# A change to a kernel

A Trainium2 kernel in raw Bass. Each change is traced through the code before it is run; then its result is given, and at the end why.

## The inputs

From the reference program:

~~~python
kernel_name = 'mk_hybrid_d1_jaxref_r4_1ec242'
~~~

The reference program's inputs, by name, type and shape:

~~~text
L0_attn_a_x: float32 [16, 512, 256]
L0_attn_a_w_qkv: float32 [256, 768]
L0_attn_a_b_qkv: float32 [768]
L0_attn_a_w_out: float32 [256, 256]
L0_attn_a_b_out: float32 [256]
L0_attn_b_Wq: float32 [256, 512]
L0_attn_b_bq: float32 [512]
L0_attn_b_Wk: float32 [256, 512]
L0_attn_b_bk: float32 [512]
L0_attn_b_Wv: float32 [256, 512]
L0_attn_b_bv: float32 [512]
L0_attn_b_Wg: float32 [256, 512]
L0_attn_b_bg: float32 [512]
L0_attn_b_Wo: float32 [512, 256]
L0_attn_b_bo: float32 [256]
L0_ffn_Wg: float32 [16, 256]
L0_ffn_bias_corr: float32 [16]
L0_ffn_W1: float32 [16, 128, 256]
L0_ffn_W2: float32 [16, 256, 128]
L0_ffn_Ws1: float32 [256, 256]
L0_ffn_Ws2: float32 [256, 256]
~~~

## The kernel

This version passes the check below. Parts that the changes do not touch are left out, as marked.

~~~python
from contextlib import ExitStack
import concourse.bass as bass
from concourse import mybir
P = 128
F32 = mybir.dt.float32
F32R = mybir.dt.float32r
BF16 = mybir.dt.bfloat16
ALU = mybir.AluOpType
ACT = mybir.ActivationFunctionType
AX = mybir.AxisListType
H = 256
KT = H // P
SEQ = 512
TB = SEQ // P
# ... lines 15 to 32 left out
def seq_rows(eng, dram, s):
    row = s * SEQ if isinstance(s, int) else eng.snap(s * SEQ)
    return dram[bass.ds(row, SEQ), :].rearrange("(b p) h -> p b h", p=P)
def row_broadcast(vec):
    return vec.partition_broadcast(P)
I32 = mybir.dt.int32
U32 = mybir.dt.uint32
EXPERTS, GROUPS, TOP_GROUPS, TOP_K, SCALE = 16, 4, 2, 4, 2.5
NE = EXPERTS + 2
PER_GROUP = EXPERTS // GROUPS
WE = 2 * H
# ... lines 44 to 57 stand in the diff
QT = HEADS // HT
PAIR = 2 * DH
PT = HT // 2
# ... lines 61 to 92 left out
    before = []
# ... lines 94 to 97 left out
def phase_a(nc, x_in, x_out, w_qkv, b_qkv, w_out, b_out, nseq):
    UNITS = units_of_scores()
    NU = len(UNITS)
# ... lines 101 to 110 left out
    FRONT = [use for _, use in timed]
# ... lines 112 to 118 left out
    NFA, NFD = sum(by_act), NF - sum(by_act)
    at = {use: i for i, use in enumerate(FRONT)}
# ... lines 121 to 124 left out
    TAIL = [("N", 0), ("N", 1), ("C", 0), ("N", 2), ("N", 3), ("C", 1), ("O", 0), ("O", 1)]
# ... lines 126 to 130 left out
    with ExitStack() as ctx:
        def sb(name, shape, dt=F32):
            return ctx.enter_context(nc.sbuf_tensor("a_" + name, shape, dt))
# ... lines 134 to 175 left out
        FB = ctx.enter_context(nc.psum_tensor("a_FB", [P, 3, 512], F32))
        PV = ctx.enter_context(nc.psum_tensor("a_PV", [P, 512], F32))
        TL = ctx.enter_context(nc.psum_tensor("a_TL", [P, 512], F32))
        w_loaded, w_ready = sem("w_loaded"), sem("w_ready")
# ... lines 180 to 199 left out
        p_done = sem("p_done")
# ... lines 201 to 207 left out
        C_AT = [TAIL.index(("C", t)) for t in range(2)]
# ... lines 209 to 219 left out
        with nc.Block() as block:
# ... lines 221 to 231 left out
            def _(sp):
# ... lines 233 to 239 left out
                def m_rows(s, g):
                    src, h0, h1 = (mTg, 0, GLOBAL) if g == 0 else (mTl, GLOBAL, HEADS)
                    last = 2 * t_last[0] + 1 if g == 0 else 2 * NU - 1
                    made = in_register(sp, ev(s, NFD, dve_no[mt_at[g]]))
                    used = in_register(sp, ev(s - 1, 2 * NU, last))
# ... lines 245 to 415 left out
            def _(dve):
# ... lines 417 to 524 left out
                def body(s, par, tail, core, front):
                    for u in range(NU):
# ... lines 527 to 538 left out
                        if isinstance(s, int) and s == -1 and u == WEIGHTS_SLOT:
                            dve.wait_ge(w_ready, 14)
                            for name, parts in (("kh", (1, 1, 0)), ("kl", (0, 0, 1)), ("qh", (1, 0, 1)), ("ql", (0, 1, 0))):
                                for i, used in enumerate(parts):
                                    nc.vector.tensor_copy(sel[name][:, :, i], sel0[:, :, i] if used else selz[:]).then_inc(dve_ready, 1)
# ... lines 544 to 546 left out
                            nc.vector.tensor_tensor(wl[:], wraw[:], wh[:].bitcast(F32), ALU.subtract).then_inc(dve_ready, 1)
                            nc.vector.tensor_tensor(wol[:], oraw[:], woh[:].bitcast(F32), ALU.subtract).then_inc(dve_ready, 1)
# ... lines 549 to 564 left out
            def _(pe):
# ... lines 566 to 671 left out
                def body(s, par, tail, core, front):
                    for u in range(NU):
# ... lines 674 to 689 left out
                        for i in LATE_AT.get(u, ()) if tail else ():
                            tail_use(s - 1, i)
                        if u not in PE_FIRST:
# ... lines 693 to 705 stand in the diff
            return ctx.enter_context(nc.sbuf_tensor(tag + name, shape, dt))
        def ps(name, shape):
            return ctx.enter_context(nc.psum_tensor(tag + name, shape, F32))
# ... lines 709 to 711 left out
        ident, zeros = sb("ident", [P, P]), sb("zeros", [P, H])
        ones, before = sb("ones", [P, P], BF16), sb("before", [P, P], BF16)
        tri4 = sb("tri4", [P, GROUPS, GROUPS])
        tri16 = sb("tri16", [P, EXPERTS, EXPERTS])
        iota_e, iota_t, regs0 = sb("iota_e", [P, EXPERTS]), sb("iota_t", [P, TILES_UP]), sb("regs0", [P, EXPERTS])
# ... lines 717 to 723 stand in the diff
        xT = sb("xT", [P, KT, SEQ])
        sc = sb("sc", [P, 2, TB, EXPERTS])
        choice = sb("choice", [P, TB, EXPERTS])
# ... lines 727 to 730 left out
        top, topi, topf = sb("top", [P, TB, 8]), sb("topi", [P, TB, 8], U32), sb("topf", [P, TB, TOP_K])
# ... lines 732 to 735 left out
        posq, posp = sb("posq", [P, TB, EXPERTS]), sb("posp", [P, TB, TOP_K, EXPERTS])
        relu, g = sb("relu", [P, SEQ]), sb("g", [P, 2, SEQ])
# ... lines 738 to 747 stand in the diff
        r, ge = sb("r", [P, SEQ]), sb("ge", [P, 2, SEQ])
        ye = sb("ye", [P, 2, STEP, H])
        yg, cb = sb("yg", [P, YG, TOP_K, H]), sb("cb", [P, 2, TB, H])
# ... lines 751 to 760 stand in the diff
        xg_loaded = [sem("xg_loaded%d" % i) for i in range(XG)]
        ye_stored = [sem("ye_stored%d" % i) for i in range(2)]
        gathered = [sem("gathered%d" % i) for i in range(YG)]
        cb_loaded, o_stored = [sem("cb_loaded%d" % i) for i in range(2)], [sem("o_stored%d" % i) for i in range(2)]
        NCONST = 13
        def used(sem, ring, i):
            return sem[i % ring], 16 * (i // ring + 1)
        USES = ("T0", "T1", "X", "L", "Z0", "Z1", "Y0", "Y1")
        def bank(j, kind):
            return (len(USES) * j + USES.index(kind)) % 3
        def bank_free(pe, j, kind):
            i = len(USES) * j + USES.index(kind) - 3
            if i < 0 or (i == USES.index("X")):
# ... lines 774 to 777 left out
            elif kind == "X":
                pe.wait_ge(pos_done, j)
            elif kind == "L":
                pe.wait_ge(ex_done, j + 1)
            elif kind in ("Z0", "Z1"):
                pe.wait_ge(relu_done, 2 * j + 1 + (kind == "Z1"))
            else:
                pe.wait_ge(base_done, 2 * j + 1 + (kind == "Y1"))
        def rows(dram, s):
            return dram[s * SEQ:(s + 1) * SEQ, :].rearrange("(b p) h -> p b h", p=P)
        with nc.Block() as block:
            @block.sync
            def _(sp):
                def load_x(s):
                    if s >= XIN:
                        sp.wait_ge(*used(b_stored, XIN, s - XIN))
                    sp.dma_start(xin[:, s % XIN], rows(x_in, s)).then_inc(x_loaded[s % XIN], 16)
# ... lines 795 to 816 stand in the diff
                    n, u = v // NSTEP, v % NSTEP
                    sp.dma_start(made[n][u * STEP * P:(u + 1) * STEP * P, :].rearrange("(b p) h -> p b h", p=P), ye[:, v % 2]
                                 ).then_inc(ye_stored[v % 2], 16)
                def load_base(s):
                    sp.wait_ge(*used(b_stored, XIN, s))
                    if s >= 2:
                        sp.wait_ge(*used(o_stored, 2, s - 2))
                    sp.dma_start(cb[:, s % 2], rows(base_d, s)).then_inc(cb_loaded[s % 2], 16)
                def store_out(s):
                    sp.wait_ge(c_step, PICKS * (s + 1))
                    sp.dma_start(rows(x_out, s), cb[:, s % 2]).then_inc(o_stored[s % 2], 16)
                load_x(0)
                sp.dma_start(wg[:], w_gate.rearrange("(k p) e -> p k e", p=P)).then_inc(g_loaded, 16)
                sp.dma_start(bias[:], row_broadcast(bias_corr)).then_inc(g_loaded, 16)
                sp.dma_start(wexp[:, EXPERTS:], w_exp[:, EXPERTS:]).then_inc(sw_loaded, 16)
# ... lines 832 to 844 stand in the diff
                        store_tiles(v - 1)
                    if e == 2 and 0 <= j - 1 < nseq:
                        store_base(j - 1)
                    if 0 <= w < PER_SEQ * nseq and w % PER_SEQ == 0:
                        load_base(w // PER_SEQ)
                    if 0 <= w - 6 < PER_SEQ * nseq and (w - 6) % PER_SEQ == 0:
                        store_out((w - 6) // PER_SEQ)
                for i in range(2):
# ... lines 853 to 868 stand in the diff
                            out=slots[s // BATCH][:, :], out_offset=bass.IndirectOffsetOnAxis(ap=picks[:, i:i + 1], axis=0),
                            in_=xn[:, s % XN, b, :], in_offset=None).then_inc(scattered[s % XN], 16)
                def gather(s, b):
                    if b == 0 and s % BATCH == 0:
                        for i in range(2):
                            pool.wait_ge(ye_stored[i], 16 * (NSTEP // 2) * (s // BATCH + 1))
                    if s:
                        pool.wait_ge(c_step, PICKS * (s - 1) + TOP_K * (b + 1))
                    for k in range(TOP_K):
# ... lines 878 to 884 stand in the diff
                nc.gpsimd.memset(tri16[:], 1.0).then_inc(const, 1)
                nc.gpsimd.memset(ones[:], 1.0).then_inc(const, 1)
                nc.gpsimd.memset(zeros[:], 0.0).then_inc(const, 1)
                pool.wait_ge(const, 6)
                nc.gpsimd.affine_select(out=ident[:], in_=ident[:], compare_op=ALU.not_equal, fill=1.0,
                                        base=0, pattern=[[-1, P]], channel_multiplier=1).then_inc(const, 1)
                nc.gpsimd.affine_select(out=before[:], in_=before[:], compare_op=ALU.is_gt, fill=0.0,
                                        base=0, pattern=[[1, P]], channel_multiplier=-1).then_inc(const, 1)
                nc.gpsimd.affine_select(out=tri4[:], in_=tri4[:], compare_op=ALU.is_gt, fill=0.0, base=0,
                                        pattern=[[1, GROUPS], [-1, GROUPS]], channel_multiplier=0).then_inc(const, 1)
                nc.gpsimd.affine_select(out=tri16[:], in_=tri16[:], compare_op=ALU.is_ge, fill=0.0, base=0,
                                        pattern=[[1, EXPERTS], [-1, EXPERTS]], channel_multiplier=0).then_inc(const, 1)
                nc.gpsimd.iota(iota_e[:], [[1, EXPERTS]], base=0, channel_multiplier=0,
                               allow_small_or_imprecise_dtypes=True).then_inc(const, 1)
                nc.gpsimd.iota(iota_t[:], [[1, TILES_UP]], base=0, channel_multiplier=0,
                               allow_small_or_imprecise_dtypes=True).then_inc(const, 1)
# ... lines 901 to 917 stand in the diff
            def _(act):
                def logs(s):
# ... lines 920 to 923 left out
                def turned(s):
                    for k in range(KT):
                        act.wait_ge(t_done, KT * s + k + 1)
                        if s:
                            act.wait_ge(z_done, 2 * s)
                        nc.scalar.copy(xT[:, k], FB[:, bank(s, "T%d" % k)]).then_inc(xt_done, 1)
                def logits(s):
                    act.wait_ge(l_done, s + 1)
                    if s >= 2:
                        act.wait_ge(pos_done, s - 1)
                    nc.scalar.activation(sc[:, s % 2], FB[:, bank(s, "L"), 0:TB * EXPERTS].rearrange("p (b e) -> p b e", b=TB),
                                         ACT.Exp, scale=-1.0).then_inc(ex_done, 1)
                def shared(s, k):
                    act.wait_ge(z_done, 2 * s + k + 1)
                    if 2 * s + k:
                        act.wait_ge(g_done, 2 * s + k)
                    nc.scalar.activation(relu[:], FB[:, bank(s, "Z%d" % k)], ACT.Relu).then_inc(relu_done, 1)
                    act.wait_ge(relu_done, 2 * s + k + 1)
                    if s:
                        act.wait_ge(y_done, 2 * s)
# ... lines 944 to 950 stand in the diff
                        nc.scalar.copy(wt[:, v % WT, i], wexp[:].rearrange("p e n -> p (e n)")[:, bass.ds(at, WE)]
                                       ).then_inc(wt_act, 1)
                def tile_in(v):
                    act.wait_ge(te_done, KT * v + 1)
                    if v >= 2:
                        act.wait_ge(ze_done, v - 1)
                    nc.scalar.copy(xe[:, v % 2, 0], XT[:, 0]).then_inc(xa_done, 1)
                def tile_relu(v):
                    act.wait_ge(ze_done, v + 1)
                    if v:
                        act.wait_ge(ge_done, v)
                    nc.scalar.activation(r[:], Z[:], ACT.Relu).then_inc(re_done, 1)
                def tile_out(v):
                    act.wait_ge(ye_done, v + 1)
                    if v >= 2:
                        act.wait_ge(*used(ye_stored, 2, v - 2))
                    nc.scalar.copy(ye[:, v % 2, 0:2], Y[:, 0].rearrange("p (b h) -> p b h", b=2)).then_inc(ya_done, 1)
                nc.scalar.preload_act_table_set("natural_log_exp_and_others")
                logs(0)
# ... lines 970 to 992 stand in the diff
            def _(dve):
                n = 0
                def step(ins):
                    nonlocal n
                    ins.then_inc(d_step, 1)
                    n += 1
                def seen():
                    dve.wait_ge(d_step, n)
                def moments(s):
                    dve.wait_ge(*used(x_loaded, XIN, s))
                    for b in range(TB):
                        step(nc.vector.bn_stats(stats[:, b, :], xin[:, s % XIN, b, :]))
# ... lines 1005 to 1009 left out
                def normalise(s):
# ... lines 1011 to 1019 left out
                    if s >= XN:
                        dve.wait_ge(scattered[s % XN], 16 * PICKS * (s // XN))
# ... lines 1022 to 1025 left out
                def groups(s):
                    q = sc[:, s % 2]
                    dve.wait_ge(ex_done, s + 1)
                    step(nc.vector.tensor_scalar(q, q, 1.0, None, ALU.add))
                    seen()
                    step(nc.vector.reciprocal(q, q))
                    seen()
                    step(nc.vector.tensor_tensor(choice[:], q, bias[:].unsqueeze(1).to_broadcast([P, TB, EXPERTS]),
                                                 ALU.add))
                    seen()
                    v = choice[:].rearrange("p b (g q t) -> p (b g) q t", g=GROUPS, t=2)
                    step(nc.vector.tensor_tensor(pair_hi[:], v[:, :, :, 0], v[:, :, :, 1], ALU.max))
                    step(nc.vector.tensor_tensor(pair_lo[:], v[:, :, :, 0], v[:, :, :, 1], ALU.min))
                    seen()
                    step(nc.vector.tensor_tensor(g1[:], pair_hi[:, :, 0], pair_hi[:, :, 1], ALU.max))
                    step(nc.vector.tensor_tensor(g2[:], pair_hi[:, :, 0], pair_hi[:, :, 1], ALU.min))
                    step(nc.vector.tensor_tensor(g3[:], pair_lo[:, :, 0], pair_lo[:, :, 1], ALU.max))
                    seen()
                    step(nc.vector.tensor_tensor(g2[:], g2[:], g3[:], ALU.max))
                    seen()
                    step(nc.vector.tensor_tensor(g1[:], g1[:], g2[:], ALU.add))
                    seen()
                    gb = g1[:].rearrange("p (b g) -> p b g", b=TB)
                    mine = gb.unsqueeze(3).to_broadcast([P, TB, GROUPS, GROUPS])
                    other = gb.unsqueeze(2).to_broadcast([P, TB, GROUPS, GROUPS])
                    t4 = tri4[:].unsqueeze(1).to_broadcast([P, TB, GROUPS, GROUPS])
                    step(nc.vector.tensor_tensor(gcmp[:], other, mine, ALU.is_gt))
                    step(nc.vector.tensor_tensor(geq[:], other, mine, ALU.is_equal))
                    seen()
                    step(nc.vector.tensor_tensor(geq[:], geq[:], t4, ALU.mult))
                    seen()
                    step(nc.vector.tensor_tensor(gcmp[:], gcmp[:], geq[:], ALU.add))
                    seen()
                    step(nc.vector.tensor_reduce(gsel[:].rearrange("p (b g) -> p b g", b=TB), gcmp[:], AX.X, ALU.add))
                    seen()
                    step(nc.vector.tensor_scalar(gsel[:], gsel[:], TOP_GROUPS - 0.5, None, ALU.is_lt))
                    seen()
                def choose(s):
# ... lines 1064 to 1082 left out
                    if s:
                        dve.wait_ge(p_done, s)
                    with nc.allow_low_precision(reason="zeros and ones"):
                        nc.vector.tensor_reduce(chosen[:], oh[:].rearrange("p b k e -> p b e k"), AX.X, ALU.add
                                                ).then_inc(m_done, 1)
                def weigh(s):
# ... lines 1089 to 1099 left out
                    step(nc.vector.scalar_tensor_tensor(
                        out=wall[:, s * PICKS:(s + 1) * PICKS].rearrange("p (b k) -> p b k", b=TB), in0=tw[:], scalar=SCALE,
                        in1=wsum[:].unsqueeze(2).to_broadcast([P, TB, TOP_K]), op0=ALU.mult, op1=ALU.mult))
                def shared(s):
                    for k in range(2):
                        dve.wait_ge(y_done, 2 * s + k + 1)
                        xr = xin[:, s % XIN, 2 * k:2 * k + 2, :]
                        nc.vector.tensor_tensor(xr, FB[:, bank(s, "Y%d" % k)].rearrange("p (b h) -> p b h", b=2), xr, ALU.add
                                                ).then_inc(base_done, 1)
                def place(s):
                    dve.wait_ge(p_done, s + 1)
                    ranks = FB[:, bank(s + 1, "X")]
                    start = cnt if s % BATCH else regs0
# ... lines 1113 to 1128 stand in the diff
                    seen()
                    step(nc.vector.tensor_scalar(cti[:], cti[:], 7, None, ALU.arith_shift_right))
                    seen()
                    step(nc.vector.tensor_copy(nt[:], cti[:]))
# ... lines 1133 to 1173 stand in the diff
                        dve.wait_ge(ze_done, v - 1)
                    nc.vector.tensor_copy(xe[:, v % 2, 1], XT[:, 1]).then_inc(xd_done, 1)
                def tile_square(v):
                    dve.wait_ge(re_done, v + 1)
                    if v >= 2:
                        dve.wait_ge(ye_done, v - 1)
                    nc.vector.tensor_tensor(ge[:, v % 2], r[:], r[:], ALU.mult).then_inc(ge_done, 1)
                def tile_out(v):
                    dve.wait_ge(ye_done, v + 1)
                    if v >= 2:
                        dve.wait_ge(*used(ye_stored, 2, v - 2))
                    nc.vector.tensor_copy(ye[:, v % 2, 2:4], Y[:, 1].rearrange("p (b h) -> p b h", b=2)).then_inc(yd_done, 1)
                def combine(s, b):
                    dve.wait_ge(gathered[b], 16 * TOP_K * (s + 1))
                    if b == 0:
                        dve.wait_ge(*used(cb_loaded, 2, s))
                    for k in range(TOP_K):
                        i = s * PICKS + b * TOP_K + k
                        if k:
                            dve.wait_ge(c_step, i)
                        nc.vector.scalar_tensor_tensor(out=cb[:, s % 2, b, :], in0=yg[:, b, k, :], scalar=wall[:, i:i + 1],
                                                       in1=cb[:, s % 2, b, :], op0=ALU.mult, op1=ALU.add).then_inc(c_step, 1)
                dve.wait_ge(const, NCONST)
                dve.wait_ge(g_loaded, 32)
                moments(0)
                normalise(0)
# ... lines 1200 to 1229 stand in the diff
                    pe.wait_ge(ln_done, s + 1)
                    for k in range(KT):
                        dst = FB[:, bank(s, "T%d" % k)]
                        bank_free(pe, s, "T%d" % k)
                        for b in range(TB):
                            ins = pe.transpose(dst[:, b * P:(b + 1) * P], xn[:, s % XN, b, k * P:(k + 1) * P], ident[:])
                        ins.then_inc(t_done, 1)
                def prefix(s):
                    pe.wait_ge(m_done, s + 1)
                    bank_free(pe, s + 1, "X")
                    dst = FB[:, bank(s + 1, "X")]
# ... lines 1241 to 1247 left out
                    ins.then_inc(p_done, 1)
                def logits(s):
                    pe.wait_ge(xt_done, KT * (s + 1))
                    bank_free(pe, s, "L")
                    dst = FB[:, bank(s, "L")]
                    for b in range(TB):
                        for k in range(KT):
                            ins = pe.matmul(dst[:, b * EXPERTS:(b + 1) * EXPERTS], xT[:, k, b * P:(b + 1) * P], wg[:, k],
                                            start=(k == 0), stop=(k == KT - 1))
                    ins.then_inc(l_done, 1)
                def shared_in(s, j):
                    bank_free(pe, s, "Z%d" % j)
                    for k in range(KT):
                        ins = pe.matmul(FB[:, bank(s, "Z%d" % j)], wexp[:, EXPERTS + j, k * P:(k + 1) * P], xT[:, k],
                                        start=(k == 0), stop=(k == KT - 1))
                    ins.then_inc(z_done, 1)
                def shared_out(s):
                    pe.wait_ge(g_done, 2 * (s + 1))
                    for y in range(2):
                        bank_free(pe, s, "Y%d" % y)
                        dst = FB[:, bank(s, "Y%d" % y)]
                        for b in range(2):
                            for j in range(2):
                                ins = pe.matmul(dst[:, b * H:(b + 1) * H], g[:, j, (2 * y + b) * P:(2 * y + b + 1) * P],
# ... lines 1272 to 1278 stand in the diff
                        for b in range(STEP):
# ... lines 1280 to 1287 stand in the diff
                        pe.wait_ge(re_done, v)
                    for b in range(STEP):
                        for k in range(KT):
                            ins = pe.matmul(Z[:, b * P:(b + 1) * P], wt[:, v % WT, b, k * P:(k + 1) * P],
                                            xe[:, v % 2, k, b * P:(b + 1) * P], start=(k == 0), stop=(k == KT - 1))
                    ins.then_inc(ze_done, 1)
                def tile_made(v):
# ... lines 1295 to 1298 left out
                    for b in range(STEP):
                        ins = pe.matmul(Y[:, b // 2, (b % 2) * H:(b % 2 + 1) * H], ge[:, v % 2, b * P:(b + 1) * P],
                                        wt[:, v % WT, b, H:2 * H], start=True, stop=True)
                    ins.then_inc(ye_done, 1)
                pe.wait_ge(const, NCONST)
# ... lines 1304 to 1328 left out
def phase_b(nc, x_in, x_out, w_in, b_q, b_k, b_v, b_g, w_o, b_o, nseq):
    NP = 4 * DT
    FRONT = [("T", 0), ("T", 1)] + [(c, i) for c in "qkvg" for i in range(DT)]
# ... lines 1332 to 1338 left out
    NFA, NFD = sum(by_act), NF - sum(by_act)
# ... lines 1340 to 1346 left out
    with ExitStack() as ctx:
        def sb(name, shape, dt=F32):
            return ctx.enter_context(nc.sbuf_tensor("b_" + name, shape, dt))
# ... lines 1350 to 1374 left out
        FB = ps("FB", [P, 2, 512])
# ... lines 1376 to 1389 left out
        with nc.Block() as block:
# ... lines 1391 to 1401 left out
            def _(sp):
# ... lines 1403 to 1419 left out
                sp.dma_start(xin[:, 0], seq_rows(sp, x_in, 0)).then_inc(x_loaded, 16)
# ... lines 1421 to 1435 left out
                sp.dma_start(xin[:, 1], seq_rows(sp, x_in, 1)).then_inc(x_loaded, 16)
# ... lines 1437 to 1439 left out
            def _(pool):
# ... lines 1441 to 1447 left out
                nc.gpsimd.memset(ident[:], 0.0).then_inc(const, 1)
                nc.gpsimd.memset(maskc[:], 0.0).then_inc(const, 1)
                pool.wait_ge(const, 2)
                nc.gpsimd.affine_select(out=ident[:], in_=ident[:], compare_op=ALU.not_equal, fill=1.0,
                                        base=0, pattern=[[-1, P]], channel_multiplier=1).then_inc(const, 1)
                nc.gpsimd.affine_select(out=maskc[:], in_=maskc[:], compare_op=ALU.is_ge, fill=MASKED,
                                        base=0, pattern=[[-1, P]], channel_multiplier=1).then_inc(const, 1)
# ... lines 1455 to 1532 left out
            def _(dve):
# ... lines 1534 to 1566 left out
                def front_use(s, par, i):
                    c, k = FRONT[i]
                    src = FB[:, i % 2]
                    if c == "T":
                        at_least(dve, xh_done, ev(s, KT, k))
                        nc.vector.tensor_tensor(xl[:, k], src, xh[:, k].bitcast(F32), ALU.subtract).then_inc(f_dve, 1)
# ... lines 1573 to 1578 left out
                def body(s, par, core, front, ahead):
                    for e in range(NSLOT):
                        if core and e == D_SLOT:
# ... lines 1582 to 1588 left out
                            nc.vector.tensor_reduce(nmax[:], sm[:], AX.X, ALU.max, negate=True).then_inc(masked, 1)
# ... lines 1590 to 1595 left out
                        if core and PV_SLOT <= e < PV_SLOT + DT:
# ... lines 1597 to 1602 left out
                            nc.vector.tensor_tensor(ol[:, k % 2], o[:, k % 2], oh[:, k % 2].bitcast(F32),
                                                    ALU.subtract).then_inc(ol_done, 1)
# ... lines 1605 to 1623 left out
                dve.wait_ge(const, 4)
                iterations(dve, body)
            @block.tensor
            def _(pe):
# ... lines 1628 to 1657 left out
                def body(s, par, core, front, ahead):
                    for e in range(NSLOT):
# ... lines 1660 to 1695 left out
                        if core and W_SLOT <= e < W_SLOT + DT:
# ... lines 1697 to 1704 left out
                            ins.then_inc(y_done, 1)
                        if core and FIN_SLOT <= e < FIN_SLOT + 2:
# ... lines 1707 to 1712 left out
                            for b in range(2):
                                for c in range(KT):
                                    ins = pe.transpose(DB[:, k, b * H + c * P:b * H + (c + 1) * P],
# ... lines 1716 to 1720 left out
                pe.wait_ge(const, 4)
                iterations(pe, body)
def transformer_block(nc, w, out):
    x = w["x"].rearrange("b s h -> (b s) h")
    nseq = x.shape[0] // SEQ
    x1 = nc.dram_tensor("x_after_a", x.shape, F32, kind="Internal").ap()
    x2 = nc.dram_tensor("x_after_f", x.shape, F32, kind="Internal").ap()
# ... lines 1728 to 1738 stand in the diff
    from concourse.bass_utils import run_bass_kernel_spmd
    def get(name):
        return np.asarray(inputs[name])
# ... lines 1742 to 1744 left out
    first = np.concatenate([W1, Ws1.reshape(-1, P, h)], axis=0)
    second = np.concatenate([W2.transpose(0, 2, 1), Ws2.T.reshape(-1, P, h)], axis=0)
# ... lines 1747 to 1765 left out
~~~

## The check

Each version is built for the chip and then run in the instruction-level simulator with its race detector on. The run must end, and the outputs must be finite and agree with the reference within bounds. A version can fail by a data race, a semaphore race, a deadlock, NaN or inf, wrong values, a read of memory that it has not written, or a refusal by the build. The simulator fills memory that was never written with NaN and refuses most reads of bytes that still belong to an earlier tile.

## Change 1, to the kernel above

~~~diff
--- before.py
+++ after.py
@@ -44,14 +44,12 @@
 PICKS = TB * TOP_K
 BATCH = 4
 TOKENS = BATCH * SEQ
-REGION = TOKENS + P
-DUMMY = EXPERTS * REGION
-SLOTS = DUMMY + P
+REGION = TOKENS
 TILES = (TOP_K * TOKENS + EXPERTS * (P - 1)) // P
 STEP = 4
 NSTEP = -(-TILES // STEP)
 TILES_UP = NSTEP * STEP
-MADE = TILES_UP * P
+SLOTS = TILES_UP * P
 PER_SEQ = NSTEP // BATCH
 HEADS, GLOBAL, DH, WINDOW = 16, 4, 16, 64
 HT = P // DH
@@ -693,13 +691,15 @@
                             fronts()
                 pe.wait_ge(w_ready, 14)
                 iterations(pe, body)
-def phase_f(nc, tag, x_in, base_d, x_out, slots, made, w_gate, bias_corr, w_exp, nseq):
+def phase_f(nc, tag, fresh, x_in, base_d, x_out, slots, made, w_gate, bias_corr, w_exp, nseq):
     NG = nseq // BATCH
     NV = NSTEP * NG
-    E_AT = PER_SEQ * BATCH + 9
+    S_AT = PER_SEQ * BATCH + 4
+    E_AT = S_AT + PER_SEQ * BATCH + 2
     C_AT = E_AT + NSTEP + 2
     NT = C_AT + PER_SEQ * nseq + 5
-    XIN, XN, XG, WT, YG = 4, 3, 3, 3, TB
+    XIN, XN, XG, WT, YG = 4, 7, 3, 3, TB
+    CLEARS = 4
     sems = []
     with ExitStack() as ctx:
         def sb(name, shape, dt=F32):
@@ -717,7 +717,7 @@
         wexp = sb("wexp", [P, NE, WE])
         wg, bias = sb("wg", [P, KT, EXPERTS]), sb("bias", [P, EXPERTS])
         wall, pickf = sb("wall", [P, nseq * PICKS]), sb("pickf", [P, nseq * PICKS])
-        picks, packed = sb("picks", [P, nseq * PICKS], U32), sb("packed", [P, nseq * PICKS], U32)
+        picks = sb("picks", [P, nseq * PICKS], U32)
         xin, xn = sb("xin", [P, XIN, TB, H]), sb("xn", [P, XN, TB, H])
         stats, mv = sb("stats", [P, TB, 6]), sb("mv", [P, TB, 2])
         var, lnv, guess, yy, rstd = (sb(n, [P, TB]) for n in ("var", "lnv", "guess", "yy", "rstd"))
@@ -738,10 +738,8 @@
         cnt, nt, end, jump = (sb(n, [P, EXPERTS]) for n in ("cnt", "nt", "end", "jump"))
         cti = sb("cti", [P, EXPERTS], I32)
         tmp16 = sb("tmp16", [P, EXPERTS, EXPERTS])
-        late, laten = sb("late", [P, TILES_UP, EXPERTS]), sb("laten", [P, TILES_UP, EXPERTS])
-        et, stt = sb("et", [P, TILES_UP]), sb("stt", [P, TILES_UP])
-        rowi, wofi = sb("rowi", [P, NG, TILES_UP], I32), sb("wofi", [P, NG, TILES_UP], I32)
-        padi = sb("padi", [P, NG, EXPERTS], I32)
+        late, et = sb("late", [P, TILES_UP, EXPERTS]), sb("et", [P, TILES_UP])
+        wofi = sb("wofi", [P, NG, TILES_UP], I32)
         past, moved = sb("past", [P, BATCH * PICKS, EXPERTS - 1]), sb("moved", [P, BATCH * PICKS])
         xg, wt = sb("xg", [P, XG, STEP, H]), sb("wt", [P, WT, STEP, WE])
         xe = sb("xe", [P, 2, KT, SEQ])
@@ -751,10 +749,10 @@
         FB = ps("FB", [P, 3, 512])
         XT, Z, Y = ps("XT", [P, KT, 512]), ps("Z", [P, 512]), ps("Y", [P, 2, 512])
         names = ("const g_loaded sw_loaded w_loaded d_step ln_var ln_log ln_guess ln_done t_done xt_done l_done ex_done "
-                 "m_done p_done pos_done z_done relu_done g_done y_done base_done table_done padded wt_act wt_pool te_done "
+                 "m_done p_done pos_done z_done relu_done g_done y_done base_done table_done packed cleared wt_act wt_dve te_done "
                  "xa_done xd_done ze_done re_done ge_done ye_done ya_done yd_done c_step").split()
         (const, g_loaded, sw_loaded, w_loaded, d_step, ln_var, ln_log, ln_guess, ln_done, t_done, xt_done, l_done, ex_done,
-         m_done, p_done, pos_done, z_done, relu_done, g_done, y_done, base_done, table_done, padded, wt_act, wt_pool, te_done,
+         m_done, p_done, pos_done, z_done, relu_done, g_done, y_done, base_done, table_done, packed, cleared, wt_act, wt_dve, te_done,
          xa_done, xd_done, ze_done, re_done, ge_done, ye_done, ya_done, yd_done, c_step) = [sem(n) for n in names]
         x_loaded, b_stored = [sem("x_loaded%d" % i) for i in range(XIN)], [sem("b_stored%d" % i) for i in range(XIN)]
         scattered = [sem("scattered%d" % i) for i in range(XN)]
@@ -795,22 +793,23 @@
                 def store_base(s):
                     sp.wait_ge(base_done, 2 * (s + 1))
                     sp.dma_start(rows(base_d, s), xin[:, s % XIN]).then_inc(b_stored[s % XIN], 16)
-                def pad(n):
-                    sp.wait_ge(table_done, n + 1)
-                    for i in range(XN):
-                        last = (BATCH * (n + 1) - 1 - i) // XN
-                        sp.wait_ge(scattered[i], 16 * PICKS * (last + 1))
-                    for e in range(EXPERTS + 1):
-                        row = sp.value_load(padi[0:1, n, e:e + 1], min_val=0, max_val=DUMMY - P) if e < EXPERTS else DUMMY
-                        sp.dma_start(slots[n][bass.ds(row, P), :], zeros[:]).then_inc(padded, 16)
-                    sp.wait_ge(padded, 16 * (EXPERTS + 1) * (n + 1))
+                def clear(n, i):
+                    if n == 0 and i == 0:
+                        sp.wait_ge(const, NCONST)
+                    q = SLOTS // CLEARS
+                    sp.dma_start(slots[n][i * q:(i + 1) * q, :].rearrange("(p r) h -> p r h", p=P),
+                                 zeros[:].unsqueeze(1).to_broadcast([P, q // P, H])).then_inc(cleared, 16)
                 def load_tiles(v):
                     n, u = v // NSTEP, v % NSTEP
+                    if u == 0:
+                        for i in range(XN):
+                            last = (BATCH * (n + 1) - 1 - i) // XN
+                            if last >= 0:
+                                sp.wait_ge(scattered[i], 16 * PICKS * (last + 1))
                     if v >= XG:
                         sp.wait_ge(te_done, KT * (v - XG + 1))
-                    for i in range(STEP):
-                        row = sp.value_load(rowi[0:1, n, STEP * u + i:STEP * u + i + 1], min_val=0, max_val=DUMMY)
-                        sp.dma_start(xg[:, v % XG, i], slots[n][bass.ds(row, P), :]).then_inc(xg_loaded[v % XG], 16)
+                    sp.dma_start(xg[:, v % XG], slots[n][u * STEP * P:(u + 1) * STEP * P, :].rearrange("(b p) h -> p b h", p=P)
+                                 ).then_inc(xg_loaded[v % XG], 16)
                 def store_tiles(v):
                     sp.wait_ge(ya_done, v + 1)
                     sp.wait_ge(yd_done, v + 1)
@@ -832,13 +831,12 @@
                 load_x(1)
                 for e in range(0, EXPERTS, 4):
                     sp.dma_start(wexp[:, e:e + 4], w_exp[:, e:e + 4]).then_inc(w_loaded, 16)
-                sp.wait_ge(const, NCONST)
                 for T in range(NT):
                     j, e, v, w = T // PER_SEQ, T % PER_SEQ, T - E_AT, T - C_AT
                     if e == 1 and j + 2 < nseq:
                         load_x(j + 2)
-                    if 0 <= v + 3 < NV and (v + 3) % NSTEP == 0:
-                        pad((v + 3) // NSTEP)
+                    if fresh and e == 2 and j < nseq:
+                        clear(j // BATCH, j % BATCH)
                     if 0 <= v + 2 < NV:
                         load_tiles(v + 2)
                     if 0 <= v - 1 < NV:
@@ -853,16 +851,11 @@
                     sp.wait_ge(*used(o_stored, 2, nseq - 2 + i))
             @block.gpsimd
             def _(pool):
-                def weights(v):
-                    n, u = v // NSTEP, v % NSTEP
-                    for i in range(STEP // 2, STEP):
-                        at = pool.value_load(wofi[0:1, n, STEP * u + i:STEP * u + i + 1], min_val=0, max_val=(EXPERTS - 1) * WE)
-                        if v >= WT:
-                            pool.wait_ge(ye_done, v - WT + 1)
-                        nc.gpsimd.tensor_copy(wt[:, v % WT, i], wexp[:].rearrange("p e n -> p (e n)")[:, bass.ds(at, WE)]
-                                              ).then_inc(wt_pool, 1)
                 def scatter(s, b):
-                    pool.wait_ge(pos_done, s + 1)
+                    if s % BATCH == 0 and b == 0:
+                        pool.wait_ge(packed, s // BATCH + 1)
+                        if fresh:
+                            pool.wait_ge(cleared, 16 * CLEARS * (s // BATCH + 1))
                     for k in range(TOP_K):
                         i = s * PICKS + b * TOP_K + k
                         nc.gpsimd.indirect_dma_start(
@@ -878,7 +871,7 @@
                         i = s * PICKS + b * TOP_K + k
                         nc.gpsimd.indirect_dma_start(
                             out=yg[:, b, k, :], out_offset=None, in_=made[s // BATCH][:, :],
-                            in_offset=bass.IndirectOffsetOnAxis(ap=packed[:, i:i + 1], axis=0)).then_inc(gathered[b], 16)
+                            in_offset=bass.IndirectOffsetOnAxis(ap=picks[:, i:i + 1], axis=0)).then_inc(gathered[b], 16)
                 nc.gpsimd.memset(ident[:], 0.0).then_inc(const, 1)
                 nc.gpsimd.memset(before[:], 1.0).then_inc(const, 1)
                 nc.gpsimd.memset(tri4[:], 1.0).then_inc(const, 1)
@@ -901,17 +894,9 @@
                 nc.gpsimd.iota(regs0[:], [[REGION, EXPERTS]], base=0, channel_multiplier=0,
                                allow_small_or_imprecise_dtypes=True).then_inc(const, 1)
                 for T in range(NT):
-                    j, e, v, w = T // PER_SEQ, T % PER_SEQ, T - E_AT, T - C_AT
-                    if 0 <= v + 1 < NV:
-                        if v + 1 == 0:
-                            pool.wait_ge(w_loaded, 64)
-                        if (v + 1) % NSTEP == 0:
-                            pool.wait_ge(table_done, (v + 1) // NSTEP + 1)
-                        weights(v + 1)
-                    if e >= 2 and 0 <= j - 1 < nseq:
-                        scatter(j - 1, e - 2)
-                    if e == 0 and 0 <= j - 2 < nseq:
-                        scatter(j - 2, 3)
+                    w = T - C_AT
+                    if 0 <= T - S_AT < PER_SEQ * nseq and (T - S_AT) % PER_SEQ < TB:
+                        scatter((T - S_AT) // PER_SEQ, (T - S_AT) % PER_SEQ)
                     if 0 <= w < PER_SEQ * nseq and w % PER_SEQ < TB:
                         gather(w // PER_SEQ, w % PER_SEQ)
             @block.scalar
@@ -944,7 +929,7 @@
                     nc.scalar.activation(g[:, k], relu[:], ACT.Square).then_inc(g_done, 1)
                 def weights(v):
                     n, u = v // NSTEP, v % NSTEP
-                    for i in range(STEP // 2):
+                    for i in range(1, STEP):
                         at = act.value_load(wofi[0:1, n, STEP * u + i:STEP * u + i + 1], min_val=0, max_val=(EXPERTS - 1) * WE)
                         if v >= WT:
                             act.wait_ge(ye_done, v - WT + 1)
@@ -970,23 +955,22 @@
                 for T in range(NT):
                     j, e, v = T // PER_SEQ, T % PER_SEQ, T - E_AT
                     if 0 <= v + 1 < NV:
-                        tile_in(v + 1)
-                    if e == 0 and j < nseq:
-                        turned(j)
-                    if 0 <= v < NV:
-                        tile_relu(v)
-                    if e == 1 and j < nseq:
-                        logits(j)
-                    if e in (2, 3) and j < nseq:
-                        shared(j, e - 2)
-                    if 0 <= v - 1 < NV:
-                        tile_out(v - 1)
-                    if 0 <= v + 1 < NV:
                         if v + 1 == 0:
                             act.wait_ge(w_loaded, 64)
                         if (v + 1) % NSTEP == 0:
                             act.wait_ge(table_done, (v + 1) // NSTEP + 1)
                         weights(v + 1)
+                        tile_in(v + 1)
+                    if 0 <= v < NV:
+                        tile_relu(v)
+                    if 0 <= v - 1 < NV:
+                        tile_out(v - 1)
+                    if e == 0 and j < nseq:
+                        turned(j)
+                    if e == 1 and j < nseq:
+                        logits(j)
+                    if e in (2, 3) and j < nseq:
+                        shared(j, e - 2)
                     if e == 3 and j + 1 < nseq:
                         logs(j + 1)
             @block.vector
@@ -1113,16 +1097,16 @@
                     step(nc.vector.tensor_tensor(posq[:], ranks[:, 0:TB * EXPERTS].rearrange("p (b e) -> p b e", b=TB),
                                                  start[:].unsqueeze(1).to_broadcast([P, TB, EXPERTS]), ALU.add))
                     seen()
-                    step(nc.vector.tensor_tensor(cnt[:], ranks[:, TB * EXPERTS:(TB + 1) * EXPERTS], start[:], ALU.add))
+                    nc.vector.tensor_tensor(cnt[:], ranks[:, TB * EXPERTS:(TB + 1) * EXPERTS], start[:], ALU.add
+                                            ).then_inc(pos_done, 1)
                     step(nc.vector.tensor_tensor(posp[:], oh[:], posq[:].unsqueeze(2).to_broadcast([P, TB, TOP_K, EXPERTS]),
                                                  ALU.mult))
                     seen()
                     w = slice(s * PICKS, (s + 1) * PICKS)
                     step(nc.vector.tensor_reduce(pickf[:, w].rearrange("p (b k) -> p b k", b=TB), posp[:], AX.X, ALU.add))
                     seen()
-                    nc.vector.tensor_copy(picks[:, w], pickf[:, w]).then_inc(pos_done, 1)
                 def table(n):
-                    step(nc.vector.tensor_copy(padi[:, n], cnt[:]))
+                    dve.wait_ge(pos_done, BATCH * (n + 1))
                     step(nc.vector.tensor_tensor(nt[:], cnt[:], regs0[:], ALU.subtract))
                     seen()
                     step(nc.vector.tensor_scalar(cti[:], nt[:], float(P - 1), None, ALU.add))
@@ -1133,41 +1117,35 @@
                     seen()
                     step(nc.vector.tensor_tensor(tmp16[:], tri16[:], nt[:].unsqueeze(1).to_broadcast([P, EXPERTS, EXPERTS]),
                                                  ALU.mult))
+                    step(nc.vector.tensor_scalar(jump[:], nt[:], float(P), float(REGION), ALU.mult, ALU.subtract))
                     seen()
                     step(nc.vector.tensor_reduce(end[:], tmp16[:], AX.X, ALU.add))
                     seen()
                     step(nc.vector.tensor_tensor(late[:], end[:].unsqueeze(1).to_broadcast([P, TILES_UP, EXPERTS]),
                                                  iota_t[:].unsqueeze(2).to_broadcast([P, TILES_UP, EXPERTS]), ALU.is_le))
                     seen()
-                    step(nc.vector.tensor_tensor(laten[:], late[:], nt[:].unsqueeze(1).to_broadcast([P, TILES_UP, EXPERTS]), ALU.mult))
                     step(nc.vector.tensor_reduce(et[:], late[:], AX.X, ALU.add))
                     seen()
-                    step(nc.vector.tensor_reduce(stt[:], laten[:], AX.X, ALU.add))
-                    seen()
-                    step(nc.vector.tensor_tensor(stt[:], iota_t[:], stt[:], ALU.subtract))
-                    seen()
-                    step(nc.vector.tensor_scalar(stt[:], stt[:], float(P), None, ALU.mult))
-                    seen()
-                    step(nc.vector.scalar_tensor_tensor(out=stt[:], in0=et[:], scalar=float(REGION), in1=stt[:],
-                                                        op0=ALU.mult, op1=ALU.add))
-                    seen()
-                    step(nc.vector.tensor_scalar(rowi[:, n], stt[:], float(DUMMY), None, ALU.min))
-                    step(nc.vector.tensor_scalar(wofi[:, n], et[:], float(EXPERTS - 1), float(WE), ALU.min, ALU.mult))
-                    seen()
-                    nc.vector.tensor_scalar(jump[:], nt[:], float(P), float(REGION), ALU.mult, ALU.subtract).then_inc(table_done, 1)
+                    nc.vector.tensor_scalar(wofi[:, n], et[:], float(EXPERTS - 1), float(WE), ALU.min, ALU.mult
+                                            ).then_inc(table_done, 1)
                 def pack(n):
                     w = slice(n * BATCH * PICKS, (n + 1) * BATCH * PICKS)
                     shape = [P, BATCH * PICKS, EXPERTS - 1]
                     step(nc.vector.tensor_tensor(past[:], pickf[:, w].unsqueeze(2).to_broadcast(shape),
                                                  regs0[:, 1:].unsqueeze(1).to_broadcast(shape), ALU.is_ge))
                     seen()
-                    dve.wait_ge(table_done, n + 1)
                     step(nc.vector.tensor_tensor(past[:], past[:], jump[:, 0:EXPERTS - 1].unsqueeze(1).to_broadcast(shape), ALU.mult))
                     seen()
                     step(nc.vector.tensor_reduce(moved[:], past[:], AX.X, ALU.add))
                     seen()
-                    step(nc.vector.tensor_tensor(packed[:, w], pickf[:, w], moved[:], ALU.add))
-                    seen()
+                    nc.vector.tensor_tensor(picks[:, w], pickf[:, w], moved[:], ALU.add).then_inc(packed, 1)
+                def weights(v):
+                    n, u = v // NSTEP, v % NSTEP
+                    at = dve.value_load(wofi[0:1, n, STEP * u:STEP * u + 1], min_val=0, max_val=(EXPERTS - 1) * WE)
+                    if v >= WT:
+                        dve.wait_ge(ye_done, v - WT + 1)
+                    nc.vector.tensor_copy(wt[:, v % WT, 0], wexp[:].rearrange("p e n -> p (e n)")[:, bass.ds(at, WE)]
+                                          ).then_inc(wt_dve, 1)
                 def tile_in(v):
                     dve.wait_ge(te_done, KT * v + 2)
                     if v >= 2:
@@ -1200,30 +1178,35 @@
                 for T in range(NT):
                     j, e, v, w = T // PER_SEQ, T % PER_SEQ, T - E_AT, T - C_AT - 2
                     if 0 <= v + 1 < NV:
+                        if v + 1 == 0:
+                            dve.wait_ge(w_loaded, 64)
+                        if (v + 1) % NSTEP == 0:
+                            dve.wait_ge(table_done, (v + 1) // NSTEP + 1)
+                        weights(v + 1)
                         tile_in(v + 1)
                     if e == 0 and 0 <= j - 1 < nseq:
                         shared(j - 1)
-                    if e == 2 and j < nseq:
-                        groups(j)
+                    if 0 <= w < PER_SEQ * nseq and w % PER_SEQ < TB:
+                        combine(w // PER_SEQ, w % PER_SEQ)
                     if 0 <= v < NV:
                         tile_square(v)
+                    if 0 <= v - 1 < NV:
+                        tile_out(v - 1)
                     if e == 1 and 0 <= j - 1 < nseq:
                         place(j - 1)
                         weigh(j - 1)
+                    if e == 1 and j and j % BATCH == 0 and j <= nseq:
+                        table(j // BATCH - 1)
+                    if e == 2 and j < nseq:
+                        groups(j)
+                    if e == 2 and j and j % BATCH == 0 and j <= nseq:
+                        pack(j // BATCH - 1)
                     if e == 3 and j < nseq:
                         choose(j)
-                    if 0 <= v - 1 < NV:
-                        tile_out(v - 1)
-                    if e == 2 and j and j % BATCH == 0 and j <= nseq:
-                        table(j // BATCH - 1)
-                    if e == 4 and j and j % BATCH == 0 and j <= nseq:
-                        pack(j // BATCH - 1)
                     if e == 3 and j + 1 < nseq:
                         moments(j + 1)
                     if e == 4 and j + 1 < nseq:
                         normalise(j + 1)
-                    if 0 <= w < PER_SEQ * nseq and w % PER_SEQ < TB:
-                        combine(w // PER_SEQ, w % PER_SEQ)
             @block.tensor
             def _(pe):
                 def turn(s):
@@ -1272,7 +1255,7 @@
                                                 wexp[:, EXPERTS + j, H:2 * H], start=(j == 0), stop=(j == 1))
                         ins.then_inc(y_done, 1)
                 def tile_turn(v):
-                    pe.wait_ge(xg_loaded[v % XG], 16 * STEP * (v // XG + 1))
+                    pe.wait_ge(*used(xg_loaded, XG, v))
                     for k in range(KT):
                         if v:
                             pe.wait_ge(xd_done if k else xa_done, v)
@@ -1280,8 +1263,8 @@
                             ins = pe.transpose(XT[:, k, b * P:(b + 1) * P], xg[:, v % XG, b, k * P:(k + 1) * P], ident[:])
                         ins.then_inc(te_done, 1)
                 def tile_hidden(v):
-                    pe.wait_ge(wt_act, (STEP // 2) * (v + 1))
-                    pe.wait_ge(wt_pool, (STEP // 2) * (v + 1))
+                    pe.wait_ge(wt_act, (STEP - 1) * (v + 1))
+                    pe.wait_ge(wt_dve, v + 1)
                     pe.wait_ge(xa_done, v + 1)
                     pe.wait_ge(xd_done, v + 1)
                     if v:
@@ -1728,11 +1711,11 @@
     x3 = nc.dram_tensor("x_after_b", x.shape, F32, kind="Internal").ap()
     bases = nc.dram_tensor("bases", x.shape, F32, kind="Internal").ap()
     slots = [nc.dram_tensor("slots%d" % n, (SLOTS, H), F32, kind="Internal").ap() for n in range(nseq // BATCH)]
-    made = [nc.dram_tensor("made%d" % n, (MADE, H), F32, kind="Internal").ap() for n in range(nseq // BATCH)]
+    made = [nc.dram_tensor("made%d" % n, (SLOTS, H), F32, kind="Internal").ap() for n in range(nseq // BATCH)]
     phase_a(nc, x, x1, w["w_qkv"], w["b_qkv"], w["w_out"], w["b_out"], nseq)
-    phase_f(nc, "f1_", x1, bases, x2, slots, made, w["w_gate"], w["bias_corr"], w["w_exp"], nseq)
+    phase_f(nc, "f1_", True, x1, bases, x2, slots, made, w["w_gate"], w["bias_corr"], w["w_exp"], nseq)
     phase_b(nc, x2, x3, w["w_in"], w["b_q"], w["b_k"], w["b_v"], w["b_g"], w["w_o"], w["b_o"], nseq)
-    phase_f(nc, "f2_", x3, bases, out.rearrange("b s h -> (b s) h"), slots, made, w["w_gate"], w["bias_corr"], w["w_exp"], nseq)
+    phase_f(nc, "f2_", False, x3, bases, out.rearrange("b s h -> (b s) h"), slots, made, w["w_gate"], w["bias_corr"], w["w_exp"], nseq)
 def kernel(**inputs):
     import numpy as np
     import concourse.bacc as bacc
~~~

### Trace

1. The diff in order.
 - Constants: `REGION` 2176 to 2048, `DUMMY` and `MADE` removed, `SLOTS = TILES_UP * P`.
 - `phase_f`: new `fresh`, `S_AT`, a later `E_AT`, `XN` 3 to 7, `CLEARS = 4`.
 - SBUF: `packed`, `laten`, `stt`, `rowi`, `padi` go.
 - Semaphores: `padded`, `wt_pool` out; `packed`, `cleared`, `wt_dve` in.
 - SP: `pad` out, `clear` in; `load_tiles` becomes one DMA with waits on `scattered`; the `const` wait moves into `clear`.
 - Pool: `weights` out; `scatter` waits on `packed` and `cleared`; `gather` reads `picks`; the loop is rescheduled.
 - ACT: `weights` covers i = 1..3; loop reordered.
 - DVE: `pos_done` moves to the `cnt` write; `table` and `pack` are shortened; `weights` takes i = 0; loop reordered.
 - PE: waits match the new counts.
 - Callers: `True` for f1, `False` for f2.

2. Numbers. `TILES` = (8192 + 2032)//128 = 79, `NSTEP` = 20, `TILES_UP` = 80, `SLOTS` = 10240, `PER_SEQ` = 5. `S_AT` = 24, `E_AT` = 46, `C_AT` = 68. `nseq` is `x.shape[0] // SEQ` = 16 * 512 // 512 = 16. The `last` formula covers several groups: `NG` = 4, `NV` = 80.

3. Can a rank spill into the next region now that the extra P rows are gone? A token picks an expert at most once, so rank is at most 2047 and `pickf` < (e+1)*2048. `past` counts thresholds e*2048 with `ALU.is_ge`, so it is exact. `moved` sums nt*128 - 2048 over earlier experts, giving rank plus earlier tiles * 128, which is below 79*128. Indices stay within 10240 rows, and all values are exact in fp32.

4. `pos_done` now fires on the `cnt` write. Bank X is read by `posq` (followed by `seen()`) and by `cnt` itself, so `bank_free` for Z1, which waits `pos_done`, still covers the bank's readers. Is the next `place`'s read of `cnt` ordered? `shared_in(j, 1)` on PE waits `pos_done >= j`; its `z_done` leads through ACT and `y_done` to DVE `shared(j)`, which precedes `place(j)`. Ordered. `table` waits `pos_done` = BATCH*(n+1). `logits(s)` waits `pos_done` s-1; no instruction between the old and new increment points reads `sc`.

5. `jump` is written under `step` with `seen()` before `pack`. The last op of `pack` increments `packed` only; the next write of `moved` comes at `pack(1)`, T = 42. Before it, `normalise(7)` at T = 34 waits `scattered[0]` 256, which follows Pool's wait on `packed`. Ordered.

6. `xn` ring: `normalise(s)` at T = 5s-1 needs `scatter(s-7)`, whose last trip is T = 5s-8. No cycle. The scatter of `xn` relies on `packed`; `pack(0)` comes after place(3), which depends on PE's `turn(3)`, which waited `ln_done`. The data is there.

7. `load_tiles(0)` at T = 44 waits `scattered[0..3]` >= 256; for i = 4..6, `last` = -1 is skipped. n = 1: i = 0 waits 512, the others 256. Can scatter(7) fill the 256 early? Its `xn` comes from `normalise(7)`, which itself waited for 256. It cannot.

8. Weights: ACT gives 3 per step, DVE 1; PE waits `(STEP - 1) * (v + 1)` and `v + 1`. Both engines wait `w_loaded` 64 and `table_done` first. For v' the wait `ye_done` v'-2 belongs to `tile_made(v'-3)`, which depends on earlier trips only. `value_load` limits match `wofi`, capped at 15*512.

9. Late schedule: `store_tiles(19)` at T = 66, `gather(0)` T = 68, `combine(0)` T = 70, `store_out(0)` T = 74, `load_base(s)` T = 68+5s after `store_out(s-2)` T = 64+5s. `store_tiles(39)` T = 86 precedes `gather(4)` T = 88. `NT` = 153 and the last `store_out` falls at T = 149. No deadlock found.

10. Space: `xn` grows by 16384 bytes per partition, while about 8 KB goes. The large tensors (`wexp` 36864, `xn` 28672, `wt` 24576, `xin` 16384, `yg` 16384, `xg` 12288 and the rest) come to roughly 190 KiB against about 208. It fits.

11. `clear`: q = 2560, q//P = 20, so destination and source are both [128, 20, 256]. `zeros` is covered by the `const` wait. f2 skips clearing, but the rows hold finite f1 data and unpicked rows are never gathered. The f2 SP needs no constants.

12. Does `cleared` identify the right DMAs? The increments are `.then_inc(cleared, 16)` for every (n, i), issued at T = 2, 7, 12, 17 for n = 0 and at T = 22, 27, 32, 37 for n = 1. The wait is `pool.wait_ge(cleared, 16 * CLEARS * (s // BATCH + 1))`: 64 for the first group. What stops `clear(1, 0)` from being issued before `clear(0, 3)` has landed? SP's printed waits between T = 17 and 22 are on `b_stored` in `load_x` and `base_done` in `store_base`. None is on `cleared`, and SP never waits on it, whereas the removed `pad` ended with `sp.wait_ge(padded, ...)`. Nor does `clear(1, 0)` depend on Pool having passed its wait for 64.

13. Is queue order enough? All clears go on SP's queue, but the Trainium skill's page "DMA: Bandwidth & Descriptors" says completion is not FIFO per issuing engine, and that two in-flight DMAs sharing one semaphore can meet a wait early through the later one's partial increments. Here n = 0 supplies exactly 64, and the increments of n = 1 follow on the same semaphore. If they stood in for one of n = 0, Pool could scatter into `slots[0]` while `clear(0, 3)` still writes zeros. The wait is ambiguous in structure if no other wait orders `clear(1, 0)` behind the first group.

14. Contrast with the other DMA semaphores: `xg_loaded`, `ye_stored`, `cb_loaded`, `gathered` and `scattered` rotate, or their next issue depends on the prior completion. For `ye_stored`, store 20 needs `tile_out(20)`, which waited store 18. `w_loaded` is awaited at its full total. `cleared` itself SP never waits on.

15. Weighing: indices, counts, space and schedule hold. The remaining doubt is the `cleared` wait for 64, which increments of the second group could meet if nothing orders them behind the first; an overwrite of `slots[0]` would be its consequence. It rests on `nseq` exceeding 4 and on the detector not treating one queue as in-order. The forecast is a semaphore race in f1 at the first group's scatter.

Verdict before the run: it fails with a semaphore race (chance of passing: 30 in 100).

### Result

The version passed the check. It also gave the right result on a Trainium2 chip.

## Why change 1 passed

A near version deadlocked:

~~~text
DeadlockException: Deadlock detected!
simulate(): machine quiescent with 25 timeline(s) still parked — deadlock:
  core 0 I-11156: parked on SemWait { wait: SyncWait { sync_type: semaphore, id: 155, ant_name: Some("f1_te_done"), wait_mode: sem_ge_imm, wait_value: Some(1), wait_reg: None }, receive_overhead_ns: 8 }
  core 0 I-16523: parked on SemWait { wait: SyncWait { sync_type: semaphore, id: 155, ant_name: Some("f1_te_done"), wait_mode: sem_ge_imm, wait_value: Some(2), wait_reg: None }, receive_overhead_ns: 7 }
[cut]
~~~

From that version to this one:

~~~diff
--- before.py
+++ after.py
@@ -1256,5 +1256,5 @@
                         ins.then_inc(y_done, 1)
                 def tile_turn(v):
-                    pe.wait_ge(xg_loaded[v % XG], 16 * STEP * (v // XG + 1))
+                    pe.wait_ge(*used(xg_loaded, XG, v))
                     for k in range(KT):
                         if v:
~~~

The easiest place to break was the count of `xg_loaded`. `load_tiles` used to issue `STEP` = 4 DMAs per trip, or 64 on the slot's semaphore. It now issues one, or 16. The PE's wait must shrink with it, and `pe.wait_ge(*used(xg_loaded, XG, v))` asks for 16 * (v // 3 + 1): 16 for v = 0, 32 for v = 3.

The near version kept `16 * STEP * (v // XG + 1)`, which is 64 at v = 0. `xg_loaded[0]` holds 16 by then, and its next increment belongs to `load_tiles(3)`, which first needs `sp.wait_ge(te_done, KT * (v - XG + 1))`, that is 2. Only `tile_turn(0)` produces those two, so the cycle closes.

The message fits. The wait for `f1_te_done` 1 is likely ACT's `tile_in(0)`. The wait for 2 is likely DVE's `tile_in(0)` or SP before `load_tiles(3)`; the message does not name the engine. The deciding rule, that increments before a wait must sum to its value, comes from the code.

The other changed counts also agree: `wt_act` 3 and `wt_dve` 1 per trip, and `cleared` 64 per group.

The trace in hindsight. Steps 12 to 15 turned a suspected shared-semaphore hazard into the forecast. They assumed that the checker flags it; that `nseq` exceeds 4 is settled by the printed input shape, which gives 16. With four sequences no `clear(1, i)` exists. With more, nothing printed makes SP wait for `cleared` before `clear(1, 0)`, but `load_x(6)` waits on `b_stored[2]`, raised by `store_base(2)`, which SP issued behind `clear(0, 3)` on the same 16 engines; by the skill's page "DMA: Bandwidth & Descriptors" each engine's increment lands after its earlier writes, so the first group has landed by then. The chip gave the right result, and the four clears, issued at T = 2 to 17, were down before `clear(1, 0)`. How the checker credits that order is not shown.

The trace never worked through the `xg_loaded` count. Step 1 says "PE waits match the new counts" and step 14 only that `xg_loaded` rotates. One `then_inc(..., 16)` per trip against `used`, which returns `16 * (i // ring + 1)`, would have shown that the riskiest recount closes.

To carry over. When several DMAs per ring slot are merged into one, recompute every wait on that slot's semaphore for the first trip and the first reuse. Report a wait for part of the count of a semaphore shared by DMAs in flight, as a hazard, unless the later DMAs are ordered behind the counted ones or behind the wait.
